# A change to a kernel

A Trainium2 kernel in raw Bass. Each change is traced through the code before it is run; then its result is given, and at the end why.

## The inputs

The reference program's inputs, by name, type and shape:

~~~text
x: float32 [8, 512, 256]
ctx_512: float32 [8, 1024, 128]
L0_attn_conv_w: float32 [256, 1, 3, 3]
L0_attn_pe_w: float32 [256, 256]
L0_attn_qkv_w: float32 [768, 256]
L0_attn_out_w: float32 [256, 256]
L0_xattn_Wk: float32 [256, 256]
L0_xattn_bk: float32 [256]
L0_xattn_Wq: float32 [256, 256]
L0_xattn_bq: float32 [256]
L0_xattn_Wv: float32 [256, 256]
L0_xattn_bv: float32 [256]
L0_xattn_Wck: float32 [128, 256]
L0_xattn_bck: float32 [256]
L0_xattn_Wcq: float32 [256, 256]
L0_xattn_bcq: float32 [256]
L0_xattn_Wcv: float32 [128, 256]
L0_xattn_bcv: float32 [256]
L0_xattn_Wp: float32 [256, 256]
L0_xattn_bp: float32 [256]
L0_ffn_signatures_raw: float32 [64, 256]
L0_ffn_knot_values: float32 [8]
L0_ffn_temperature: float32 [1]
L0_ffn_compress_w1: float32 [256, 64]
L0_ffn_compress_b1: float32 [64]
L0_ffn_compress_w2: float32 [64, 2]
L0_ffn_compress_b2: float32 [2]
L0_ffn_spline_w1: float32 [64, 2, 16]
L0_ffn_spline_b1: float32 [64, 16]
L0_ffn_spline_w2: float32 [64, 16, 1]
L0_ffn_spline_b2: float32 [64, 1]
L0_ffn_directions: float32 [64, 256]
L0_ffn_norm_gamma: float32 [256]
L0_ffn_norm_beta: float32 [256]
L0_ffn_output_scale: float32 [1]
~~~

## The kernel

This version passes the check below. Parts that the changes do not touch are left out, as marked.

~~~python
import concourse.bass as bass
from concourse import mybir
from contextlib import ExitStack
class Steps:
    def __init__(self, sem, per_batch, b):
        self.sem, self.per_batch, self.b, self.n = sem, per_batch, b, 0
    def mark(self, instruction):
        instruction.then_inc(self.sem, 1)
        self.n += 1
    def wait(self, engine):
        engine.wait_ge(self.sem, self.b * self.per_batch + self.n)
    def end(self):
        assert self.n == self.per_batch, (self.n, self.per_batch)
def decoder_layer(nc, x, xT, ctxT, conv_w, peT, qkvT, outT, Wk, bk, Wq, bq, Wv, bv, Wck, bck, Wcq, bcq,
                  Wcv, bcv, Wp, bp, signatures, knots, temperature, cw1, cb1, cw2, cb2, sw1, sb1, sw2, sb2,
                  directions, gamma, beta, output_scale, out):
    fp32 = mybir.dt.float32
    bf16 = mybir.dt.bfloat16
    ALU = mybir.AluOpType
    ACT = mybir.ActivationFunctionType
    AX = mybir.AxisListType
    B, S, D = x.shape
    CC, SC = ctxT.shape[1:]
    H, HD, P = 16, 16, 128
    KD = D // P
    NT = S // P
    NC = SC // P
    RH = S // H
    TILES = signatures.shape[0]
    CL, TPC = 8, TILES // 8
    NK = knots.shape[0]
    HID = cw1.shape[1]
    G = sw1.shape[2]
    SCALE = 1.0 / HD ** 0.5
    SHIFT = 6 * HD
    ROWS = SHIFT + 3
    RUNS = [(0, 3, 0, 0), (3, 2, 1, 0), (5, 1, 2, 0)]
    MASKED = -1.0e30
    EPS = 1e-5
    ST = CL + TILES
    T_W1 = D
    T_B1 = T_W1 + 2 * G
    T_W2 = T_B1 + G
    T_B2 = T_W2 + G
    TABLE = T_B2 + 1
    SELF, CROSS = 0, 1
    GROUP = 32
    ROUNDS = [[(CROSS, 0, 0), (CROSS, 1, 1), (CROSS, 2, 2), (SELF, 0, 3)],
              [(CROSS, 3, 0), (CROSS, 4, 1), (CROSS, 5, 2), (SELF, 1, 3)],
              [(CROSS, 6, 0), (CROSS, 7, 1), (SELF, 2, 3), (SELF, 3, 3)]]
    SCORES = [(CROSS, 0), (CROSS, 1), (CROSS, 2), (CROSS, 3), (CROSS, 4), (SELF, 3), (SELF, 2), (SELF, 1), (SELF, 0),
              (CROSS, 5), (CROSS, 6), (CROSS, 7)]
    FIRST_SCORES = [(SELF, j) for j in range(4)] + [(CROSS, j) for j in range(8)]
    SELF_MAXIMA = 9
    GROUP_TILES = [[(k, t) for r in ROUNDS for k, t, g in r if g == group] for group in range(4)]
    UNITS = 10
    PART_BUFS = 4
    FIRST = 1
    PV_FIRST = 5
    DVE_STEPS = 100
    SIG_STEPS = 20
    POOL_STEPS = 4
    ctx = ExitStack()
    with ctx:
        def sb(name, shape, dt=fp32):
            return ctx.enter_context(nc.sbuf_tensor(name, shape, dt))
        def sem(name):
            return ctx.enter_context(nc.semaphore(name))
# ... lines 69 to 72 left out
        wq_sb, wk_sb, wv_sb = sb("wq_sb", [P, KD, D]), sb("wk_sb", [P, KD, D]), sb("wv_sb", [P, KD, D])
        wcq_sb, wck_sb, wcv_sb = sb("wcq_sb", [P, KD, D]), sb("wck_sb", [P, D]), sb("wcv_sb", [P, D])
        wp_sb = sb("wp_sb", [P, KD, D])
        bq_col, bk_col = sb("bq_col", [P, KD]), sb("bk_col", [P, KD])
        bcq_col, bck_col = sb("bcq_col", [P, KD]), sb("bck_col", [P, KD])
# ... lines 78 to 97 left out
        featB = sb("featB", [P, KD, S])
        x_res = sb("x_res", [P, NT, D])
# ... lines 100 to 106 left out
        q_self, k_self = sb("q_self", [P, H, S], bf16), sb("k_self", [P, H, S], bf16)
        q_cross, k_cross = sb("q_cross", [P, H, S], bf16), sb("k_cross", [P, H, SC], bf16)
# ... lines 109 to 115 left out
        work = sb("work", [P, 6144])
# ... lines 117 to 130 left out
        parts = work[:, 0:3072].bitcast(bf16).rearrange("p (a s n) -> p a s n", a=PART_BUFS, s=3)
# ... lines 132 to 134 left out
        N = NT * ST
        def piece(i, n, t=NT):
            return work[:, 512 * i:512 * i + n].rearrange("p (t n) -> p t n", t=t)
# ... lines 138 to 150 left out
        bank = ctx.enter_context(nc.psum_tensor("bank", [P, 8, 512], fp32))
        def bankb(i, n=1):
            return bank[:, i:i + n, :].rearrange("p a n -> p (a n)").bitcast(bf16)
        waited = {e: sem(f"waited_{n}") for n, e in (("pe", nc.tensor), ("dve", nc.vector), ("pool", nc.gpsimd), ("sp", nc.sync))}
        w_in, x_in, xn_in, ctx_in = sem("w_in"), sem("x_in"), sem("xn_in"), sem("ctx_in")
        const_ready, init_step = sem("const_ready"), sem("init_step")
# ... lines 157 to 162 left out
        n1_step, p1_ready, p1_tr, p1_evac = sem("n1_step"), sem("p1_ready"), sem("p1_tr"), sem("p1_evac")
        o1_mm, o1_evac = sem("o1_mm"), sem("o1_evac")
        feat_tr, feat_evac = sem("feat_tr"), sem("feat_evac")
        out_mm, res_done = sem("out_mm"), sem("res_done")
        ln_stats, ln_rstd, ln_done = sem("ln_stats"), sem("ln_rstd"), sem("ln_done")
        pj_mm, pj_hi, pj_rest, pj_mid, pj_parts = (sem(n) for n in ("pj_mm", "pj_hi", "pj_rest", "pj_mid", "pj_parts"))
        stack_in = [sem("stack_in_self"), sem("stack_in_cross")]
        qk1_out = [sem(f"qk1_out{i}") for i in range(4)]
        parts_out = [sem(f"parts_out{i}") for i in range(PART_BUFS)]
        vj_mm, vj_evac = sem("vj_mm"), sem("vj_evac")
        s_mm, max_done = sem("s_mm"), sem("max_done")
        cross_max, q1_ready = sem("cross_max"), sem("q1_ready")
        parts_ready = [sem("parts_self"), sem("parts_cross")]
        max_tr = [sem("max_tr_self"), sem("max_tr_cross")]
        max_rows, m_step = sem("max_rows"), sem("m_step")
        sT_mm, pT_ready = sem("sT_mm"), sem("pT_ready")
# ... lines 179 to 183 left out
        out_dma = sem("out_dma")
        def own_wait(engine):
            engine.sem_inc(waited[engine], 1)
        def wide(w):
            return w.rearrange("(k p) n -> p k n", p=P)
# ... lines 189 to 197 left out
                   (cb1_col[:], cb1.rearrange("(p o) -> p o", o=1)), (cw2_sb[:], cw2),
                   (cb2_row[:], cb2.partition_broadcast(P)), (table[:, 0:D], directions),
                   (table[:, T_W1:T_B1], sw1.rearrange("t i g -> t (i g)")), (table[:, T_B1:T_W2], sb1),
                   (table[:, T_W2:T_B2], sw2.rearrange("t g o -> t (g o)")), (table[:, T_B2:TABLE], sb2)]
        W_IN = 16 * len(weights)
        unit_list = [(k_cross, 0, 0), (k_cross, 1, 0), (k_cross, 0, S), (k_cross, 1, S),
                     (q_self, 0, 0), (q_self, 1, 0), (k_self, 0, 0), (k_self, 1, 0), (q_cross, 0, 0), (q_cross, 1, 0)]
        unit_bias = [bck_col, bck_col, bck_col, bck_col, bq_col, bq_col, bk_col, bk_col, bcq_col, bcq_col]
        CTX_UNITS = 4
        SELF_UNITS = range(4, 8)
        STACK_IN = (16 * len(RUNS) * len(SELF_UNITS), 16 * len(RUNS) * (UNITS - len(SELF_UNITS)))
        PAIRS, CTX_PAIRS = (NT + NC) // 2, NC // 2
        HT = H // KD
        def parts_stored(b, u):
            per_batch = len(range(u % PART_BUFS, UNITS, PART_BUFS))
            return (b * per_batch + u // PART_BUFS + 1) * 16
        qk_dram = nc.dram_tensor("qk_dram", (2 * KD, P, S), bf16, kind="Internal").ap()
        parts_dram = nc.dram_tensor("parts_dram", (UNITS, 3, P, S), bf16, kind="Internal").ap()
        block = ctx.enter_context(nc.Block())
        @block.sync
        def _(sp):
            for primed in (qk1_in, out_dma):
                sp.sem_inc(primed, FIRST)
            for dst, src in weights:
                sp.dma_start(dst, src).then_inc(w_in, 16)
            def load_x(b):
                sp.wait_ge(conv_done, FIRST + b * KD)
                for k in range(KD):
                    sp.dma_start(xT_pad[:, k, 1:S + 1], xT[b, k * P:(k + 1) * P, :]).then_inc(x_in, 16)
            def chunks(b):
                sp.wait_ge(sT_mm, FIRST + b * H * 8)
                own_wait(nc.sync)
                sp.wait_ge(s_mm, FIRST + b * H * 12)
                own_wait(nc.sync)
                for i in range(2 * KD):
                    sp.wait_ge(qk_evac, b * 2 * KD + i + 1)
                    sp.dma_start(qk_dram[i], qk_nat[:, i, :]).then_inc(qk1_out[i], 16)
                for i in range(2 * KD):
                    sp.wait_ge(qk1_out[i], b * 16 + 16)
                    dst = (q1_chunks if i < KD else k1T)[0:HD, 8 * (i % KD):8 * (i % KD) + 8, :]
                    sp.dma_start(dst, qk_dram[i].rearrange("(c j) s -> j c s", j=HD)).then_inc(qk1_in, 16)
            def batch(b, last=False):
                sp.wait_ge(vj_mm, FIRST + b * PAIRS)
                own_wait(nc.sync)
                sp.wait_ge(pj_mm, FIRST + b * UNITS)
                own_wait(nc.sync)
                sp.dma_start(ctx_sb[:], ctxT[b]).then_inc(ctx_in, 16)
                sp.wait_ge(ln_done, FIRST + b * 4)
                sp.dma_start(x_res[:], x[b].rearrange("(t p) d -> p t d", p=P)).then_inc(xn_in, 16)
                if not last:
                    load_x(b + 1)
                sp.wait_ge(s1_mm, (b + 1) * H * NT)
                own_wait(nc.sync)
                for u in range(UNITS + 1):
                    if u < UNITS:
                        sp.wait_ge(pj_parts, b * UNITS + u + 1)
                        sp.dma_start(parts_dram[u].rearrange("s p n -> p s n"), parts[:, u % PART_BUFS]).then_inc(parts_out[u % PART_BUFS], 16)
                    if u > 0:
                        stack, m, c0 = unit_list[u - 1]
                        sp.wait_ge(parts_out[(u - 1) % PART_BUFS], parts_stored(b, u - 1))
                        for group, n, q_part, k_part in RUNS:
                            dst = stack[HD * group:HD * (group + n), HT * m:HT * (m + 1), c0:c0 + S]
                            if stack is q_self or stack is q_cross:
                                dst = dst.rearrange("p h n -> p (h n)")
                                src = parts_dram[u - 1, q_part].rearrange("(j h) n -> j (h n)", h=HT).unsqueeze(0).broadcast_to([n, HD, HT * S])
                            else:
                                src = parts_dram[u - 1, k_part:k_part + n].rearrange("s (j h) n -> (s j) h n", h=HT)
                            sp.dma_start(dst, src).then_inc(stack_in[SELF if u - 1 in SELF_UNITS else CROSS], 16)
                if not last:
                    chunks(b + 1)
                sp.wait_ge(ln_done, FIRST + 4 * (b + 1))
                sp.dma_start(out[b].rearrange("(t p) d -> p t d", p=P), y_sb[:]).then_inc(out_dma, 16)
            sp.wait_ge(const_ready, 1)
            load_x(0)
            chunks(0)
            with sp.Fori(0, B - 1) as b:
                batch(b)
            batch(B - 1, last=True)
            sp.wait_ge(out_dma, FIRST + 16 * B)
        @block.gpsimd
        def _(pool):
# ... lines 279 to 281 left out
            def init(ins):
                ins.then_inc(init_step, 1)
                n[0] += 1
                pool.wait_ge(init_step, n[0])
# ... lines 286 to 312 left out
            def first_values(b):
                pool.wait_ge(v_evac, b * 2 + 2)
                own_wait(nc.gpsimd)
                for q in range(4):
                    for a in range(4):
                        src = v_nat[RH * q:RH * (q + 1), :, :].rearrange("p g (t a j) -> p g t a j", t=4, a=4)[:, :, :, a, :]
                        dst = v1[RH * a:RH * (a + 1), :, :, :].rearrange("p (g q) t j -> p g q t j", q=4)[:, :, q]
                        nc.gpsimd.tensor_copy(dst, src).then_inc(v1_ready, 1)
                pool.wait_ge(v1_ready, (b + 1) * 16)
                own_wait(nc.gpsimd)
            def batch(b, last=False):
                def rstd(k):
                    pool.wait_ge(ln_stats, b * 16 + 4 * k + 4)
                    own_wait(nc.gpsimd)
                    nc.gpsimd.tensor_scalar(ln_var[:], mv[:, :, 1], EPS, None, ALU.add).then_inc(pool_step, 1)
                    pool.wait_ge(pool_step, b * POOL_STEPS + k + 1)
                    nc.gpsimd.tensor_tensor(ln_r[:], ln_var[:], minus_half[:], ALU.pow).then_inc(ln_rstd, 1)
# ... lines 330 to 375 left out
        def _(act):
# ... lines 377 to 380 left out
            def first_qk(b, *tiles):
                for i in tiles:
                    act.wait_ge(qk_mm, b * 2 * KD + i + 1)
                    if i == 0:
                        act.wait_ge(qk1_in, FIRST + b * 16 * 2 * KD)
                    nc.scalar.copy(qk_nat[:, i, :], bank[:, 6 + i % 2, :]).then_inc(qk_evac, 1)
            def first_v(b):
                for i in range(2):
                    act.wait_ge(v_mm, b * 2 + i + 1)
                    nc.scalar.copy(v_nat[:, 2 * i:2 * i + 2, :].rearrange("p a n -> p (a n)"), bank[:, 4 + i, :]).then_inc(v_evac, 1)
            def first_queries(b):
                act.wait_ge(qk1_in, FIRST + (b + 1) * 16 * 2 * KD)
                for q in range(4):
                    nc.scalar.copy(q1T[0:HD, S * 4 * q:S * 4 * (q + 1)].rearrange("p (s c) -> p c s", c=16),
                                   q1_chunks[:, :, P * q:P * (q + 1)]).then_inc(q1_ready, 1)
            def batch(b, last=False):
                def exp1(h, p):
                    u = b * H + h
                    act.wait_ge(s1_neg, u + 1)
                    if not (isinstance(h, int) and h == 0):
                        act.wait_ge(p1_tr, FIRST + u - 1)
                    for t in range(NT):
                        nc.scalar.activation(e1[:, p, t, :], s1[:, p, t, :], ACT.Exp, bias=neg1[:, p, t:t + 1],
                                             scale=SCALE, accum_out=den1[:, p, t:t + 1]).then_inc(e1_ready, 1)
                def evac1(h):
                    u = b * H + h
                    act.wait_ge(p1_tr, FIRST + u + 1)
                    act.wait_ge(o1_mm, FIRST + u)
                    for i in range(2):
                        nc.scalar.copy(p1T[:, 2 * i:2 * i + 2, :].rearrange("p a n -> p (a n)"), bankb(4 + i)).then_inc(p1_evac, 1)
# ... lines 411 to 418 left out
                evac1(H - 1)
                def features(k, dst, src):
                    act.wait_ge(feat_tr, b * 4 + k + 1)
                    nc.scalar.copy(dst[:].rearrange("p k n -> p (k n)"), src).then_inc(feat_evac, 1)
                def high(u):
                    m = unit_list[u][1]
                    act.wait_ge(pj_mm, FIRST + b * UNITS + u + 1)
                    if u == 0:
                        act.wait_ge(pv_mm, PV_FIRST + b * 4 * H)
                    elif u >= PART_BUFS:
                        act.wait_ge(parts_out[u % PART_BUFS], parts_stored(b, u - PART_BUFS))
                    nc.scalar.activation(parts[:, u % PART_BUFS, 0, :], bank[:, 4 + u % 4, :], ACT.Identity,
                                         bias=unit_bias[u][:, m:m + 1], scale=1.0).then_inc(pj_hi, 1)
                def middle(u):
                    act.wait_ge(pj_rest, b * UNITS + u + 1)
                    nc.scalar.copy(parts[:, u % PART_BUFS, 1, :], rest[:, u % 3, :]).then_inc(pj_mid, 1)
                features(0, featA, bankb(3))
                high(0)
                for u in range(1, UNITS):
                    if u == CTX_UNITS:
                        middle(u - 1)
                        features(1, featB, bank[:, 0:2, :].rearrange("p a n -> p (a n)"))
                        high(u)
                    else:
                        high(u)
                        middle(u - 1)
                middle(UNITS - 1)
                def probabilities(kind, h, p):
                    n = b * H + h
                    for u in range(4):
                        act.wait_ge(sT_mm, FIRST + n * 8 + 4 * kind + u + 1)
                        c = 2 + 2 * (u % 2)
                        if kind == SELF:
                            nc.scalar.activation(pT_self[p][:, u, P * u:S], bank[:, c, 0:S - P * u], ACT.Exp,
                                                 scale=SCALE).then_inc(pT_ready, 1)
                        else:
                            nc.scalar.activation(pT_cross[:, 2 * u:2 * u + 2, :], bank[:, c:c + 2, :], ACT.Exp,
                                                 scale=SCALE).then_inc(pT_ready, 1)
                def groups(h):
                    act.wait_ge(pv_mm, PV_FIRST + (b * H + h) * 4 + 4)
                    nc.scalar.copy(o_groups, bank[:, 6, :]).then_inc(pv_evac, 1)
                def head(h, p):
                    probabilities(SELF, h, p)
                    groups(h - 1)
                    probabilities(CROSS, h, p)
                probabilities(SELF, 0, 0)
                probabilities(CROSS, 0, 0)
                with act.Fori(0, H // 2 - 1) as i:
                    for n in range(2):
                        head(i * 2 + (n + 1), (n + 1) % 2)
                head(H - 1, 1)
                groups(H - 1)
# ... lines 471 to 474 left out
                features(3, featB, bank[:, 2:4, :].rearrange("p a n -> p (a n)"))
                act.wait_ge(route_mm, b + 1)
                nc.scalar.activation(gate_in.rearrange("p (t n) -> p t n", t=NT), bank[:, 0, 0:N].rearrange("p (t n) -> p t n", t=NT),
                                     ACT.Exp, scale=temp[:, 2:3]).then_inc(gate_exp, 1)
                act.wait_ge(gelu_in, b + 1)
                nc.scalar.activation(hT, bank[0:HID, 1, :], ACT.Gelu, bias=cb1_col[:, 0:1], scale=1.0).then_inc(gelu_done, 1)
                if not last:
                    first_qk(b + 1, 2, 3)
                    first_queries(b + 1)
                act.wait_ge(comp_b, b + 1)
                nc.scalar.activation(comp, comp_in, ACT.Tanh).then_inc(comp_done, 1)
                act.wait_ge(expert_tr, b + 1)
                nc.scalar.copy(expertT, bank[0:TILES, 3, :]).then_inc(expert_evac, 1)
            first_qk(0, 0, 1, 2, 3)
# ... lines 489 to 494 left out
        def _(dve):
# ... lines 496 to 501 left out
            def link(ins):
                ins.then_inc(sig_ready, 1)
                setup[0] += 1
                dve.wait_ge(sig_ready, setup[0])
# ... lines 506 to 510 left out
            SIG_NAT = setup[0]
# ... lines 512 to 525 left out
            def convolve(b):
                dve.wait_ge(x_in, b * 16 * KD + 16 * KD)
                for k in range(KD):
                    nc.vector.tensor_scalar(xs[:, k, :], xT_pad[:, k, 0:S], conv_sb[:, k, 0:1], None, ALU.mult).then_inc(conv_step, 1)
                    dve.wait_ge(conv_step, (b * KD + k) * 2 + 1)
                    nc.vector.scalar_tensor_tensor(xs[:, k, :], xT_pad[:, k, 1:S + 1], conv_sb[:, k, 1:2],
                                                   xs[:, k, :], ALU.mult, ALU.add).then_inc(conv_step, 1)
                    dve.wait_ge(conv_step, (b * KD + k) * 2 + 2)
                    nc.vector.scalar_tensor_tensor(xs[:, k, :], xT_pad[:, k, 2:S + 2], conv_sb[:, k, 2:3],
                                                   xs[:, k, :], ALU.mult, ALU.add).then_inc(conv_done, 1)
            def add_position(b):
                dve.wait_ge(pe_mm, b * KD + KD)
                for k in range(KD):
                    nc.vector.tensor_tensor(xs[:, k, :], bank[:, 4 + k, :], xs[:, k, :], ALU.add).then_inc(xs_ready, 1)
            def batch(b, last=False):
                st = Steps(dve_step, DVE_STEPS, b)
                def do(ins):
                    st.mark(ins)
                    st.wait(dve)
                def layernorm(k, src, dst):
                    for t in range(NT):
                        st.mark(nc.vector.bn_stats(stats[:, t, :], src[:, t, :]))
                    st.wait(dve)
                    own_wait(nc.vector)
                    for t in range(NT):
                        nc.vector.bn_aggr(mv[:, t, :], stats[:, t, :]).then_inc(ln_stats, 1)
                    dve.wait_ge(ln_stats, b * 16 + 4 * k + 4)
                    dve.wait_ge(ln_rstd, b * 4 + k + 1)
                    for t in range(NT):
                        ins = nc.vector.tensor_scalar(dst[:, t, :], src[:, t, :], mv[:, t, 0:1], ln_r[:, t:t + 1],
                                                      ALU.subtract, ALU.mult)
                        if t < NT - 1:
                            st.mark(ins)
                        else:
                            ins.then_inc(ln_done, 1)
                    st.wait(dve)
                    dve.wait_ge(ln_done, FIRST + b * 4 + k + 1)
                def scores1(h, p):
                    u = b * H + h
                    for t in range(NT):
                        dve.wait_ge(s1_mm, u * 4 + t + 1)
                        nc.vector.tensor_scalar(s1[:, p, t, :], bank[:, t, :], 1.0, None, ALU.mult, ALU.max,
                                                accum_out=max1[:, p, t:t + 1]).then_inc(s1_evac, 1)
                    dve.wait_ge(s1_evac, u * 4 + 4)
                    nc.vector.tensor_scalar(neg1[:, p, :], max1[:, p, :], -SCALE, None, ALU.mult).then_inc(s1_neg, 1)
                def norm1(h, p):
                    u = b * H + h
                    dve.wait_ge(e1_ready, u * 4 + 4)
                    nc.vector.tensor_copy(denb1[:, p, :], den1[:, p, :]).then_inc(n1_step, 1)
                    dve.wait_ge(n1_step, u * 2 + 1)
                    nc.vector.reciprocal(rden1[:, p, :], denb1[:, p, :]).then_inc(n1_step, 1)
                    dve.wait_ge(n1_step, u * 2 + 2)
                    for t in range(NT):
                        nc.vector.tensor_scalar(e1[:, p, t, :], e1[:, p, t, :], rden1[:, p, t:t + 1], None,
                                                ALU.mult).then_inc(p1_ready, 1)
                def out1(h):
                    u = b * H + h
                    dve.wait_ge(o1_mm, FIRST + u + 1)
                    nc.vector.tensor_copy(o_nat[:, :, bass.ts(h, HD)],
                                          bank[:, 6, 0:NT * HD].rearrange("p (t j) -> p t j", t=NT)).then_inc(o1_evac, 1)
                scores1(0, 0)
                scores1(1, 1)
# ... lines 588 to 596 left out
                out1(H - 1)
                def remainder(u):
                    m = unit_list[u][1]
                    dve.wait_ge(pj_hi, b * UNITS + u + 1)
                    if u >= 3:
                        dve.wait_ge(pj_parts, b * UNITS + u - 2)
                    nc.vector.scalar_tensor_tensor(rest[:, u % 3, :], bank[:, 4 + u % 4, :], unit_bias[u][:, m:m + 1],
                                                   parts[:, u % PART_BUFS, 0, :], ALU.add, ALU.subtract).then_inc(pj_rest, 1)
                def lowest(u):
                    dve.wait_ge(pj_mid, b * UNITS + u + 1)
                    nc.vector.tensor_tensor(parts[:, u % PART_BUFS, 2, :], rest[:, u % 3, :], parts[:, u % PART_BUFS, 1, :],
                                            ALU.subtract).then_inc(pj_parts, 1)
                def values(i):
                    dve.wait_ge(vj_mm, FIRST + b * PAIRS + i + 1)
                    row, t = (bcv_row, NT + 2 * i) if i < CTX_PAIRS else (bv_row, 2 * (i - CTX_PAIRS))
                    nc.vector.tensor_tensor(v_all[:, t:t + 2, :, 0:HD], bank[:, 2 + i % 2, :].rearrange("p (t h j) -> p t h j", t=2, h=H),
                                            row[:].rearrange("p (h j) -> p h j", h=H).unsqueeze(1).broadcast_to([P, 2, H, HD]),
                                            ALU.add).then_inc(vj_evac, 1)
                remainder(0)
                remainder(1)
                lowest(0)
                dve.wait_ge(xn_in, b * 16 + 16)
                for i in range(2):
                    dve.wait_ge(out_mm, b * 4 + i + 1)
                    nc.vector.tensor_tensor(x_res[:, 2 * i:2 * i + 2, :].rearrange("p a n -> p (a n)"),
                                            x_res[:, 2 * i:2 * i + 2, :].rearrange("p a n -> p (a n)"), bank[:, i, :],
                                            ALU.add).then_inc(res_done, 1)
                dve.wait_ge(res_done, b * 2 + 2)
                layernorm(0, x_res, x_res)
                for u in range(2, CTX_UNITS):
                    remainder(u)
                    lowest(u - 1)
                lowest(CTX_UNITS - 1)
                for i in range(CTX_PAIRS):
                    values(i)
                remainder(CTX_UNITS)
                for u in range(CTX_UNITS + 1, UNITS):
                    remainder(u)
                    lowest(u - 1)
                lowest(UNITS - 1)
                for i in range(CTX_PAIRS, PAIRS):
                    values(i)
                def maxima(h, p, i, order=SCORES):
                    kind, j = order[i]
                    n = b * H + h
                    if kind == SELF and j == (3 if order is SCORES else 0):
                        dve.wait_ge(parts_ready[SELF], FIRST + n)
                    if kind == CROSS and j == 0 and order is SCORES:
                        dve.wait_ge(cross_max, FIRST + n - 1)
                    dve.wait_ge(s_mm, FIRST + n * 12 + i + 1)
                    if kind == SELF:
                        nc.vector.tensor_reduce(max_self[:, j:j + 1], bank[:, i % 2, 0:P * (j + 1)], AX.X, ALU.max).then_inc(max_done, 1)
                    else:
                        nc.vector.tensor_reduce(max_half[:, p, j // 2, j % 2:j % 2 + 1], bank[:, i % 2, :], AX.X, ALU.max).then_inc(max_done, 1)
                def cross_top(h, p):
                    n = b * H + h
                    dve.wait_ge(max_done, n * 12 + 12)
                    dve.wait_ge(parts_ready[CROSS], FIRST + n)
                    nc.vector.tensor_tensor(max_cross[:], max_half[:, p, :, 0], max_half[:, p, :, 1], ALU.max).then_inc(cross_max, 1)
                def put_rows(kind, h):
                    dve.wait_ge(max_tr[kind], FIRST + b * H + h + 1)
                    stack = q_self if kind == SELF else q_cross
                    nc.vector.tensor_copy(stack[SHIFT:ROWS, h, :], bankb(7)[0:3, S * kind:S * (kind + 1)]).then_inc(max_rows, 1)
                def finish(h):
                    n = b * H + h
                    dve.wait_ge(o_mm, n + 1)
                    o = bank[:, 6, 0:NT * 2 * (HD + 1)].rearrange("p (t k j) -> p t k j", t=NT, k=2)
                    nc.vector.reciprocal(rec[:], o[:, :, :, HD]).then_inc(y_step, 1)
                    dve.wait_ge(y_step, n * 2 + 1)
                    nc.vector.tensor_tensor(y_tmp[:], o[:, :, :, 0:HD], rec[:].unsqueeze(3).broadcast_to([P, NT, 2, HD]),
                                            ALU.mult).then_inc(y_done, 1)
                    dve.wait_ge(y_done, FIRST + n + 1)
                    nc.vector.tensor_tensor(y_sb[:, :, bass.ts(h, HD)], y_tmp[:, :, 0, :], y_tmp[:, :, 1, :],
                                            ALU.add).then_inc(y_step, 1)
                def head(h, p, first=False, last=False):
                    def next_maxima(*places):
                        if not last:
                            for i in places:
                                maxima(h + 1, 1 - p, i)
                    next_maxima(0)
                    cross_top(h, p)
                    next_maxima(1, 2, 3)
                    put_rows(CROSS, h)
                    next_maxima(4, 5, 6, 7, 8, 9, 10)
                    if not first:
                        finish(h - 1)
                    if not last:
                        put_rows(SELF, h + 1)
                    next_maxima(11)
# ... lines 686 to 697 left out
                def over_tiles(row):
                    return row[:].unsqueeze(1).broadcast_to([P, NT, D])
# ... lines 700 to 724 left out
                def first_max(values, eq, pick):
                    do(nc.vector.tensor_reduce(top, values, AX.X, ALU.max))
                    do(nc.vector.tensor_tensor(eq, values, top.unsqueeze(2).broadcast_to([P, NT, CL]), ALU.is_equal))
                    do(nc.vector.tensor_tensor(eq, eq, first_weight[:].unsqueeze(1).broadcast_to([P, NT, CL]), ALU.mult))
                    do(nc.vector.tensor_reduce(best, eq, AX.X, ALU.max))
                    do(nc.vector.tensor_tensor(pick, eq, best.unsqueeze(2).broadcast_to([P, NT, CL]), ALU.is_equal))
# ... lines 731 to 748 left out
                def column(i):
                    return comp[:, :, i:i + 1].broadcast_to([P, NT, G])
# ... lines 751 to 775 left out
        def _(pe):
# ... lines 777 to 788 left out
            def project(dst, lhsT, rhs, tiles=KD):
                for k in range(tiles):
                    last = mm(dst, lhsT(k), rhs(k), start=(k == 0), stop=(k == tiles - 1))
                return last
            def position(b):
                pe.wait_ge(conv_done, FIRST + b * KD + KD)
                for m in range(KD):
                    project(bank[:, 4 + m, :], lambda k: pe_sb[:, k, P * m:P * (m + 1)], lambda k: xs[:, k, :]).then_inc(pe_mm, 1)
            def first_qk(b, *tiles):
                for i in tiles:
                    if i >= 2:
                        pe.wait_ge(qk_evac, b * 2 * KD + i - 1)
                    project(bank[:, 6 + i % 2, :], lambda k: qkv_sb[:, k, P * i:P * (i + 1)], lambda k: xs[:, k, :]).then_inc(qk_mm, 1)
            def first_v(b):
                for i in range(NT):
                    last = project(bank[:, 4 + i // 2, D * (i % 2):D * (i % 2 + 1)], lambda k: xs[:, k, P * i:P * (i + 1)],
                                   lambda k: qkv_sb[:, k, 2 * D:3 * D])
                    if i % 2:
                        last.then_inc(v_mm, 1)
            def batch(b, last_batch=False):
                def scores1(h, static):
                    u = b * H + h
                    for t in range(NT):
                        if not static:
                            pe.wait_ge(s1_evac, u * 4 + (t - 3))
                        mm(bank[:, t, :], q1T[:, bass.ds(h * S + P * t, P)],
                           k1T[:, :, bass.ts(h, RH)], start=True, stop=True).then_inc(s1_mm, 1)
                def transpose1(h, p):
                    u = b * H + h
                    pe.wait_ge(p1_evac, FIRST + u * 2)
                    for t in range(NT):
                        pe.wait_ge(p1_ready, FIRST + u * 4 + t + 1)
                        for j in range(4):
                            last = nc.tensor.transpose(bankb(4, 2)[:, S * j + P * t:S * j + P * (t + 1)],
                                                       e1[:, p, t, P * j:P * (j + 1)], identb[:])
                    last.then_inc(p1_tr, 1)
                def pv1(h):
                    u = b * H + h
                    pe.wait_ge(p1_evac, FIRST + u * 2 + 2)
                    pe.wait_ge(o1_evac, FIRST + u)
                    for t in range(NT):
                        for j in range(4):
                            last = mm(bank[:, 6, HD * t:HD * (t + 1)], p1T[:, j, P * t:P * (t + 1)], v1[:, h, j, :],
                                      start=(j == 0), stop=(j == 3))
                    last.then_inc(o1_mm, 1)
# ... lines 834 to 841 left out
                def head1(h, p):
                    if not (isinstance(h, int) and h == H - 1):
                        scores1(h + 1, False)
                    pv1(h - 2)
                    transpose1(h - 1, 1 - p)
# ... lines 847 to 860 left out
                def token_out(w):
                    for t in range(NT):
                        last = project(bank[:, t // 2, D * (t % 2):D * (t % 2 + 1)], lambda k: featA[:, k, P * t:P * (t + 1)],
                                       lambda k: w[:, k, :])
                        if t % 2:
                            last.then_inc(out_mm, 1)
                def to_features(src, first_bank):
                    for t in range(NT):
                        for k in range(KD):
                            last = nc.tensor.transpose(bank[:, first_bank + k, P * t:P * (t + 1)], src[:, t, P * k:P * (k + 1)], ident[:])
                    last.then_inc(feat_tr, 1)
                def unit(u):
                    stack, m, c0 = unit_list[u]
                    if u >= 4:
                        pe.wait_ge(pj_rest, b * UNITS + u - 3)
                    dst = bank[:, 4 + u % 4, :]
                    if u < CTX_UNITS:
                        mm(dst, wck_sb[:, P * m:P * (m + 1)], ctx_sb[:, c0:c0 + S], start=True, stop=True).then_inc(pj_mm, 1)
                    else:
                        w = (wq_sb, wk_sb, wcq_sb)[(u - CTX_UNITS) // 2]
                        project(dst, lambda k: w[:, k, P * m:P * (m + 1)], lambda k: featB[:, k, :]).then_inc(pj_mm, 1)
                def values(i):
                    if i >= 2:
                        pe.wait_ge(vj_evac, b * PAIRS + i - 1)
                    for half in range(2):
                        dst = bank[:, 2 + i % 2, D * half:D * (half + 1)]
                        if i < CTX_PAIRS:
                            t = 2 * i + half
                            last = mm(dst, ctx_sb[:, P * t:P * (t + 1)], wcv_sb[:], start=True, stop=True)
                        else:
                            t = 2 * (i - CTX_PAIRS) + half
                            last = project(dst, lambda k: featB[:, k, P * t:P * (t + 1)], lambda k: wv_sb[:, k, :])
                    last.then_inc(vj_mm, 1)
                pe.wait_ge(ctx_in, b * 16 + 16)
                unit(0)
                unit(1)
                pe.wait_ge(feat_evac, b * 4 + 1)
                token_out(out_sb)
                unit(2)
                unit(3)
                values(0)
                values(1)
                pe.wait_ge(ln_done, FIRST + b * 4 + 1)
                to_features(x_res, 0)
                values(2)
                values(3)
                pe.wait_ge(feat_evac, b * 4 + 2)
                for u in range(CTX_UNITS, UNITS):
                    unit(u)
                for i in range(CTX_PAIRS, PAIRS):
                    values(i)
                def scores(h, i, order=SCORES, static=False):
                    kind, j = order[i]
                    if not (static and i < 2):
                        pe.wait_ge(max_done, (b * H + h) * 12 + i - 1)
                    if kind == SELF:
                        n = P * (j + 1)
                        mm(bank[:, i % 2, 0:n], q_self[0:SHIFT, h, P * j:n], k_self[0:SHIFT, h, 0:n], start=True, stop=False)
                        mm(bank[:, i % 2, P * j:n], identb[:], mask_q[:], start=False, stop=True).then_inc(s_mm, 1)
                    else:
                        mm(bank[:, i % 2, :], q_cross[0:SHIFT, h, P * (j // 2):P * (j // 2 + 1)],
                           k_cross[0:SHIFT, h, S * (j % 2):S * (j % 2 + 1)], start=True, stop=True).then_inc(s_mm, 1)
                def max_transpose(kind, h):
                    n = b * H + h
                    pe.wait_ge(parts_ready[kind], FIRST + n + 1)
                    pe.wait_ge(max_rows, FIRST + n * 2 + kind)
                    for t in range(NT):
                        last = nc.tensor.transpose(bankb(7)[0:3, S * kind + P * t:S * kind + P * (t + 1)],
                                                   max_parts[:, kind, t, :], identb[:])
                    last.then_inc(max_tr[kind], 1)
                def scoresT(kind, h, u, static=False):
                    n = b * H + h
                    if u == 0:
                        pe.wait_ge(max_rows, FIRST + n * 2 + kind + 1)
                    if not (static and kind == SELF and u < 2):
                        pe.wait_ge(pT_ready, n * 8 + 4 * kind + u - 1)
                    c = 2 + 2 * (u % 2)
                    if kind == SELF:
                        w = S - P * u
                        mm(bank[:, c, 0:w], k_self[0:ROWS, h, P * u:P * (u + 1)], q_self[0:ROWS, h, P * u:S], start=True, stop=False)
                        mm(bank[:, c, 0:P], identb[:], mask_k[:], start=False, stop=True).then_inc(sT_mm, 1)
                    else:
                        for i in range(2):
                            t = 2 * u + i
                            last = mm(bank[:, c + i, :], k_cross[0:ROWS, h, P * t:P * (t + 1)], q_cross[0:ROWS, h, :], start=True, stop=True)
                        last.then_inc(sT_mm, 1)
# ... lines 947 to 962 left out
                def sum_groups(h):
                    pe.wait_ge(pv_evac, b * H + h + 1)
                    w = 2 * (HD + 1)
                    for t in range(NT):
                        last = mm(bank[:, 6, w * t:w * (t + 1)], o_groups[:, P * t:P * (t + 1)], gather_groups[:],
                                  start=True, stop=True)
                    last.then_inc(o_mm, 1)
                def head(h, p, first=False, last=False):
                    def next_scores(*places):
                        if not last:
                            for i in places:
                                scores(h + 1, i)
                    def outputs(r):
                        if not first:
                            pv(h - 1, 1 - p, r)
                    scoresT(SELF, h, 0, first)
                    next_scores(0)
                    scoresT(SELF, h, 1, first)
                    next_scores(1)
                    outputs(0)
                    next_scores(2)
                    scoresT(SELF, h, 2, first)
                    next_scores(3)
                    outputs(1)
                    max_transpose(CROSS, h)
                    scoresT(SELF, h, 3, first)
                    next_scores(4)
                    outputs(2)
                    next_scores(5)
                    scoresT(CROSS, h, 0)
                    next_scores(6, 7)
                    scoresT(CROSS, h, 1)
                    next_scores(8, 9)
                    scoresT(CROSS, h, 2)
                    next_scores(10)
                    if not first:
                        sum_groups(h - 1)
                    if not last:
                        max_transpose(SELF, h + 1)
                    scoresT(CROSS, h, 3)
                    next_scores(11)
                pe.wait_ge(stack_in[SELF], (b + 1) * STACK_IN[SELF])
                pe.wait_ge(vj_evac, (b + 1) * PAIRS)
                for i in range(4):
                    scores(0, i, FIRST_SCORES, static=True)
                pe.wait_ge(stack_in[CROSS], (b + 1) * STACK_IN[CROSS])
                for i in range(4, 12):
                    scores(0, i, FIRST_SCORES)
                max_transpose(SELF, 0)
                head(0, 0, first=True)
                with pe.Fori(0, H // 2 - 1) as i:
                    for p in range(2):
                        head(i * 2 + (p + 1), (p + 1) % 2)
                head(H - 1, 1, last=True)
                for r in range(len(ROUNDS)):
                    pv(H - 1, 1, r)
                sum_groups(H - 1)
# ... lines 1020 to 1034 left out
                last.then_inc(route_mm, 1)
                project(bank[0:HID, 1, :], lambda k: cw1_sb[:, k, :], lambda k: featB[:, k, :]).then_inc(gelu_in, 1)
                if not last_batch:
                    first_qk(b + 1, 2, 3)
# ... lines 1039 to 1042 left out
                pe.wait_ge(expert_ready, b * NT + NT)
                own_wait(nc.tensor)
                for t in range(NT):
                    last = nc.tensor.transpose(bank[0:TILES, 3, P * t:P * (t + 1)], expert[:, t, :], ident[:])
# ... lines 1047 to 1063 left out
_OUT = ((8, 512, 256), "float32")
def kernel(**inputs):
# ... lines 1066 to 1070 left out
    def attn(n):
        return given["L0_attn_" + n]
# ... lines 1073 to 1085 left out
    args = [nc.dram_tensor(n, a.shape, mybir.dt.from_np(a.dtype), kind="ExternalInput").ap() for n, a in arrays.items()]
    out = nc.dram_tensor("out", _OUT[0], mybir.dt.float32, kind="ExternalOutput").ap()
# ... lines 1088 to 1090 left out
~~~

## The check

Each version is built for the chip and then run in the instruction-level simulator with its race detector on. The run must end, and the outputs must be finite and agree with the reference within bounds. A version can fail by a data race, a semaphore race, a deadlock, NaN or inf, wrong values, a read of memory that it has not written, or a refusal by the build. The simulator fills memory that was never written with NaN and refuses most reads of bytes that still belong to an earlier tile.

## Change 1, to the kernel above

~~~diff
--- before.py
+++ after.py
@@ -43,7 +43,7 @@
     T_W2 = T_B1 + G
     T_B2 = T_W2 + G
     TABLE = T_B2 + 1
-    SELF, CROSS = 0, 1
+    SELF, CROSS, LATER = 0, 1, 2
     GROUP = 32
     ROUNDS = [[(CROSS, 0, 0), (CROSS, 1, 1), (CROSS, 2, 2), (SELF, 0, 3)],
               [(CROSS, 3, 0), (CROSS, 4, 1), (CROSS, 5, 2), (SELF, 1, 3)],
@@ -166,7 +166,7 @@
         out_mm, res_done = sem("out_mm"), sem("res_done")
         ln_stats, ln_rstd, ln_done = sem("ln_stats"), sem("ln_rstd"), sem("ln_done")
         pj_mm, pj_hi, pj_rest, pj_mid, pj_parts = (sem(n) for n in ("pj_mm", "pj_hi", "pj_rest", "pj_mid", "pj_parts"))
-        stack_in = [sem("stack_in_self"), sem("stack_in_cross")]
+        stack_in = [sem("stack_in_self"), sem("stack_in_cross"), sem("stack_in_later")]
         qk1_out = [sem(f"qk1_out{i}") for i in range(4)]
         parts_out = [sem(f"parts_out{i}") for i in range(PART_BUFS)]
         vj_mm, vj_evac = sem("vj_mm"), sem("vj_evac")
@@ -201,11 +201,12 @@
                    (table[:, T_W2:T_B2], sw2.rearrange("t g o -> t (g o)")), (table[:, T_B2:TABLE], sb2)]
         W_IN = 16 * len(weights)
         unit_list = [(k_cross, 0, 0), (k_cross, 1, 0), (k_cross, 0, S), (k_cross, 1, S),
-                     (q_self, 0, 0), (q_self, 1, 0), (k_self, 0, 0), (k_self, 1, 0), (q_cross, 0, 0), (q_cross, 1, 0)]
-        unit_bias = [bck_col, bck_col, bck_col, bck_col, bq_col, bq_col, bk_col, bk_col, bcq_col, bcq_col]
+                     (q_self, 0, 0), (k_self, 0, 0), (q_cross, 0, 0), (q_self, 1, 0), (k_self, 1, 0), (q_cross, 1, 0)]
+        unit_bias = [bck_col] * 4 + [bq_col, bk_col, bcq_col] * 2
         CTX_UNITS = 4
-        SELF_UNITS = range(4, 8)
-        STACK_IN = (16 * len(RUNS) * len(SELF_UNITS), 16 * len(RUNS) * (UNITS - len(SELF_UNITS)))
+        unit_in = [stack_in[CROSS]] * 4 + [stack_in[SELF], stack_in[SELF], stack_in[CROSS]] + [stack_in[LATER]] * 3
+        def stacks_loaded(b, group):
+            return (b + 1) * 16 * len(RUNS) * unit_in.count(stack_in[group])
         PAIRS, CTX_PAIRS = (NT + NC) // 2, NC // 2
         HT = H // KD
         def parts_stored(b, u):
@@ -248,21 +249,26 @@
                     load_x(b + 1)
                 sp.wait_ge(s1_mm, (b + 1) * H * NT)
                 own_wait(nc.sync)
-                for u in range(UNITS + 1):
-                    if u < UNITS:
-                        sp.wait_ge(pj_parts, b * UNITS + u + 1)
-                        sp.dma_start(parts_dram[u].rearrange("s p n -> p s n"), parts[:, u % PART_BUFS]).then_inc(parts_out[u % PART_BUFS], 16)
-                    if u > 0:
-                        stack, m, c0 = unit_list[u - 1]
-                        sp.wait_ge(parts_out[(u - 1) % PART_BUFS], parts_stored(b, u - 1))
-                        for group, n, q_part, k_part in RUNS:
-                            dst = stack[HD * group:HD * (group + n), HT * m:HT * (m + 1), c0:c0 + S]
-                            if stack is q_self or stack is q_cross:
-                                dst = dst.rearrange("p h n -> p (h n)")
-                                src = parts_dram[u - 1, q_part].rearrange("(j h) n -> j (h n)", h=HT).unsqueeze(0).broadcast_to([n, HD, HT * S])
-                            else:
-                                src = parts_dram[u - 1, k_part:k_part + n].rearrange("s (j h) n -> (s j) h n", h=HT)
-                            sp.dma_start(dst, src).then_inc(stack_in[SELF if u - 1 in SELF_UNITS else CROSS], 16)
+                def store(u):
+                    sp.wait_ge(pj_parts, b * UNITS + u + 1)
+                    sp.dma_start(parts_dram[u].rearrange("s p n -> p s n"), parts[:, u % PART_BUFS]).then_inc(parts_out[u % PART_BUFS], 16)
+                def stack_up(u):
+                    stack, m, c0 = unit_list[u]
+                    sp.wait_ge(parts_out[u % PART_BUFS], parts_stored(b, u))
+                    for group, n, q_part, k_part in RUNS:
+                        dst = stack[HD * group:HD * (group + n), HT * m:HT * (m + 1), c0:c0 + S]
+                        if stack is q_self or stack is q_cross:
+                            dst = dst.rearrange("p h n -> p (h n)")
+                            src = parts_dram[u, q_part].rearrange("(j h) n -> j (h n)", h=HT).unsqueeze(0).broadcast_to([n, HD, HT * S])
+                        else:
+                            src = parts_dram[u, k_part:k_part + n].rearrange("s (j h) n -> (s j) h n", h=HT)
+                        sp.dma_start(dst, src).then_inc(unit_in[u], 16)
+                for u in range(UNITS):
+                    store(u)
+                    if 0 < u < UNITS - 2:
+                        stack_up(u - 1)
+                for u in range(UNITS - 3, UNITS):
+                    stack_up(u)
                 if not last:
                     chunks(b + 1)
                 sp.wait_ge(ln_done, FIRST + 4 * (b + 1))
@@ -436,8 +442,8 @@
                 high(0)
                 for u in range(1, UNITS):
                     if u == CTX_UNITS:
+                        features(1, featB, bank[:, 0:2, :].rearrange("p a n -> p (a n)"))
                         middle(u - 1)
-                        features(1, featB, bank[:, 0:2, :].rearrange("p a n -> p (a n)"))
                         high(u)
                     else:
                         high(u)
@@ -461,6 +467,8 @@
                     probabilities(SELF, h, p)
                     groups(h - 1)
                     probabilities(CROSS, h, p)
+                for u in range(UNITS - PART_BUFS, UNITS):
+                    act.wait_ge(parts_out[u % PART_BUFS], parts_stored(b, u))
                 probabilities(SELF, 0, 0)
                 probabilities(CROSS, 0, 0)
                 with act.Fori(0, H // 2 - 1) as i:
@@ -542,7 +550,7 @@
                 def do(ins):
                     st.mark(ins)
                     st.wait(dve)
-                def layernorm(k, src, dst):
+                def layernorm(k, src, dst, meanwhile=None):
                     for t in range(NT):
                         st.mark(nc.vector.bn_stats(stats[:, t, :], src[:, t, :]))
                     st.wait(dve)
@@ -550,6 +558,8 @@
                     for t in range(NT):
                         nc.vector.bn_aggr(mv[:, t, :], stats[:, t, :]).then_inc(ln_stats, 1)
                     dve.wait_ge(ln_stats, b * 16 + 4 * k + 4)
+                    if meanwhile:
+                        meanwhile()
                     dve.wait_ge(ln_rstd, b * 4 + k + 1)
                     for t in range(NT):
                         ins = nc.vector.tensor_scalar(dst[:, t, :], src[:, t, :], mv[:, t, 0:1], ln_r[:, t:t + 1],
@@ -613,8 +623,6 @@
                                             row[:].rearrange("p (h j) -> p h j", h=H).unsqueeze(1).broadcast_to([P, 2, H, HD]),
                                             ALU.add).then_inc(vj_evac, 1)
                 remainder(0)
-                remainder(1)
-                lowest(0)
                 dve.wait_ge(xn_in, b * 16 + 16)
                 for i in range(2):
                     dve.wait_ge(out_mm, b * 4 + i + 1)
@@ -622,19 +630,22 @@
                                             x_res[:, 2 * i:2 * i + 2, :].rearrange("p a n -> p (a n)"), bank[:, i, :],
                                             ALU.add).then_inc(res_done, 1)
                 dve.wait_ge(res_done, b * 2 + 2)
-                layernorm(0, x_res, x_res)
+                def second_unit():
+                    remainder(1)
+                    lowest(0)
+                layernorm(0, x_res, x_res, second_unit)
                 for u in range(2, CTX_UNITS):
                     remainder(u)
                     lowest(u - 1)
                 lowest(CTX_UNITS - 1)
-                for i in range(CTX_PAIRS):
-                    values(i)
+                values(0)
+                values(1)
                 remainder(CTX_UNITS)
                 for u in range(CTX_UNITS + 1, UNITS):
                     remainder(u)
                     lowest(u - 1)
                 lowest(UNITS - 1)
-                for i in range(CTX_PAIRS, PAIRS):
+                for i in range(2, PAIRS):
                     values(i)
                 def maxima(h, p, i, order=SCORES):
                     kind, j = order[i]
@@ -877,7 +888,7 @@
                     if u < CTX_UNITS:
                         mm(dst, wck_sb[:, P * m:P * (m + 1)], ctx_sb[:, c0:c0 + S], start=True, stop=True).then_inc(pj_mm, 1)
                     else:
-                        w = (wq_sb, wk_sb, wcq_sb)[(u - CTX_UNITS) // 2]
+                        w = (wq_sb, wk_sb, wcq_sb)[(u - CTX_UNITS) % 3]
                         project(dst, lambda k: w[:, k, P * m:P * (m + 1)], lambda k: featB[:, k, :]).then_inc(pj_mm, 1)
                 def values(i):
                     if i >= 2:
@@ -893,21 +904,18 @@
                     last.then_inc(vj_mm, 1)
                 pe.wait_ge(ctx_in, b * 16 + 16)
                 unit(0)
-                unit(1)
                 pe.wait_ge(feat_evac, b * 4 + 1)
                 token_out(out_sb)
-                unit(2)
-                unit(3)
+                for u in range(1, CTX_UNITS):
+                    unit(u)
                 values(0)
                 values(1)
                 pe.wait_ge(ln_done, FIRST + b * 4 + 1)
                 to_features(x_res, 0)
-                values(2)
-                values(3)
                 pe.wait_ge(feat_evac, b * 4 + 2)
                 for u in range(CTX_UNITS, UNITS):
                     unit(u)
-                for i in range(CTX_PAIRS, PAIRS):
+                for i in range(2, PAIRS):
                     values(i)
                 def scores(h, i, order=SCORES, static=False):
                     kind, j = order[i]
@@ -1001,16 +1009,21 @@
                         max_transpose(SELF, h + 1)
                     scoresT(CROSS, h, 3)
                     next_scores(11)
-                pe.wait_ge(stack_in[SELF], (b + 1) * STACK_IN[SELF])
+                pe.wait_ge(stack_in[SELF], stacks_loaded(b, SELF))
                 pe.wait_ge(vj_evac, (b + 1) * PAIRS)
                 for i in range(4):
                     scores(0, i, FIRST_SCORES, static=True)
-                pe.wait_ge(stack_in[CROSS], (b + 1) * STACK_IN[CROSS])
+                pe.wait_ge(stack_in[CROSS], stacks_loaded(b, CROSS))
                 for i in range(4, 12):
                     scores(0, i, FIRST_SCORES)
                 max_transpose(SELF, 0)
                 head(0, 0, first=True)
-                with pe.Fori(0, H // 2 - 1) as i:
+                with pe.Fori(0, HT // 2 - 1) as i:
+                    for p in range(2):
+                        head(i * 2 + (p + 1), (p + 1) % 2)
+                pe.wait_ge(stack_in[LATER], stacks_loaded(b, LATER))
+                own_wait(nc.tensor)
+                with pe.Fori(HT // 2 - 1, H // 2 - 1) as i:
                     for p in range(2):
                         head(i * 2 + (p + 1), (p + 1) % 2)
                 head(H - 1, 1, last=True)
~~~

### Trace

1. Hunks in order.
 - `LATER = 2` and a third semaphore `stack_in_later`.
 - `unit_list` and `unit_bias` reordered; `unit_in` and `stacks_loaded` replace `STACK_IN`.
 - SP: the loop is split into `store` and `stack_up`, over `parts`, `parts_dram`, the four stacks, `parts_out` and `stack_in`.
 - ACT: at u == 4, `features(1)` precedes `middle(3)`. Four `parts_out` waits come before `probabilities(SELF, 0, 0)`.
 - DVE: `layernorm` gains `meanwhile`; `remainder(1)` and `lowest(0)` move inside it. `values(2)` and `values(3)` move behind the units.
 - PE: weight choice `% 3`; `unit(1)` moves after `token_out`; `values(2)` and `values(3)` move behind the units. The head loop is split in two with a LATER wait between.

2. Unit tables. KD = 2, H = 16, HT = 8. Units 4..9 are q_self m0, k_self m0, q_cross m0, q_self m1, k_self m1, q_cross m1. `(u - CTX_UNITS) % 3` gives wq, wk, wcq, wq, wk, wcq. The bias list `[bck_col] * 4 + [bq_col, bk_col, bcq_col] * 2` matches. All ten names, m values and offsets agree with the old set.

3. Semaphore totals. `unit_in` has CROSS for units 0-3 and 6 (5), SELF for 4 and 5 (2), LATER for 7-9 (3). Per batch that is 240, 96 and 144. `stack_up` adds 16 for each of three RUNS, so 48 per unit, and the totals agree. `unit_in.count(...)` compares semaphore objects; the same objects are stored, so identity suffices unless equality is unusual, which nothing printed suggests.

4. SP loop by hand. u = 0: store(0). u = 1: store(1), stack_up(0). u = 7: store(7), stack_up(6). u = 8 and 9: stores only. Then stack_up(7), (8), (9). Each unit is stored and stacked once. stack_up(7) waits `parts_out[3]` at (2b+2)*16, and unit 7 is the last user of slot 3. stack_up(8) waits slot 0 at (3b+3)*16, and stack_up(9) slot 1 likewise. Can a wait be met by another store's increments? stack_up(4) runs at u = 5, before store(8) is issued, and stack_up(5) runs at u = 6, before store(9). Each wait is for the full count of everything issued on that semaphore, as the Trainium skill's DMA page requires: only the full increment means landed data.

5. Does PE read heads 8-15 before LATER arrives? `head(h)` also issues `scores(h + 1)` and `max_transpose(SELF, h + 1)`. The first loop is `Fori(0, 3)`: heads 1..6, so scores reach head 7. LATER is then awaited, and `Fori(3, 7)` gives heads 7..14, with head 7 first touching head 8. At i = 3, p = 0: h = 7 and parity 1, as before. Together with head 0 and head 15 all sixteen appear once. `k_cross` m1 (units 1 and 3) is in CROSS, awaited before the cross scores. The split is exact.

6. Do the late DMAs overlap accesses by others? They write `stack[0:96, 8:16, ...]`. `put_rows` writes `stack[SHIFT:ROWS]`, rows 96..98, and PE meanwhile reads heads 0..7. The bytes are disjoint.

7. `parts` lies in `work`, as pT may do (its lines are left out). Formerly the CROSS wait on PE implied that units 8 and 9 were stored. Now ACT waits units 6, 7, 8, 9: slots 2, 3, 0, 1 at 32(b+1), 32(b+1), 48(b+1), 48(b+1). These are each slot's final counts. SP issued those stores after `pj_parts`, so `lowest(9)` has finished as well. ACT's pT writes are ordered after every read of `parts` and `rest`. Next-batch increments of `parts_out` need ACT's own `high(0)`, after these waits, so no semaphore race. If some maximum buffer written by DVE or Pool lay in `work[:, 0:3072]`, cross maxima could now race; its declaration is left out and nothing shown puts it there.

8. PE could now start attention before SP finishes, so what protects PSUM? scoresT uses banks 2-5; units 8 and 9 used banks 4 and 5, unit 6 bank 6, unit 7 bank 7. PE waits `vj_evac` at (b+1)*PAIRS. DVE issues its last `values` after `lowest(9)`, which waited `pj_mid`, which ACT gives after `pj_rest` of unit 9. So both readers of banks 4-7 are complete before `vj_evac` reaches its total. Banks 0 and 1 are covered by `feat_evac` b*4+2. Closed by `pe.wait_ge(vj_evac, (b + 1) * PAIRS)`.

9. Deadlock search in the projection section, b = 0.
 - PE: unit(0), feat_evac 1, token_out, units 1-3, values 0 and 1, ln_done, to_features, feat_evac 2, units 4-9, values 2-5.
 - ACT: features(0), high0, high1, middle0, high2, middle1, high3, middle2, features(1), middle3, high4, high5, middle4, and so on.
 - DVE: remainder0, out_mm adds, statistics, remainder1, lowest0, normalise, remainder2, lowest1, remainder3, lowest2, lowest3, values 0 and 1, remainder4.
 - remainder1 needs high1, which needs unit(1); PE issues it after token_out, with no wait on DVE. lowest0 needs middle0, behind high1; `pj_rest` 1 is given. ln_done follows. `features(1)` needs to_features, needing ln_done: given before lowest3 is reached. middle3 needs `pj_rest` 4, given by remainder3, and lowest3 then proceeds. remainder4 needs high4, which needs unit(4): `pj_rest` 1 and feat_evac 2 are given. high4 needs store(0), which needs `pj_parts` 1. No cycle.

10. Does `features(1)` before `middle(3)` need anything only middle(3) gave? Its reads of banks 0 and 1 follow `feat_tr`; featB's earlier readers are PE matmuls issued before those transposes. `middle(2)` precedes it and `pj_mid` order is intact, since middle(3) still comes next.

11. values. Banks 2 and 3: values(2) waits `vj_evac` b*6+1, given by DVE's values(0) before its unit 4. values(3) waits b*6+2. values(4) needs b*6+3, from DVE's values(2) after lowest9, which does not depend on PE values. ctx_sb is still held: SP reloads it only at `vj_mm` FIRST+b*PAIRS, the whole previous batch. Bank 3 also held the features(0) source, evacuated before token_out.

12. `meanwhile` hazards. `mv` is complete through `ln_stats` before remainder(1). The inserted instructions touch rest[0], rest[1], bank 5 and parts slots 0 and 1, not `mv`, `ln_r` or x_res. They mark no `Steps`, so DVE_STEPS is unchanged. remainder(3) waits `pj_parts` b*10+1, given by lowest(0).

13. Across batches: stack_up in b+1 waits for `s1_mm` of b+1, which PE issues after its LATER wait and all reads of batch b. So stacks, `parts_dram` and the stack_in counts do not mix. `own_wait(nc.tensor)` only increments a bookkeeping semaphore. Every added operand is of a form already legal.

14. Weighing: no fault was found. The riskiest new access is ACT's pT write over `parts` while units 8 and 9 may still be being stored, closed by `act.wait_ge(parts_out[u % PART_BUFS], parts_stored(b, u))`. Next is PE's read of heads 8-15, closed by the LATER wait before head 7. The remaining doubt is buffer placement in the omitted lines. The forecast is a pass.

Verdict before the run: it passes the check (chance of passing: 87 in 100).

### Result

The version passed the check.

## Why change 1 passed

A near version failed with a data race:

~~~text
RaceCondition: Single-core race (core 0)
WRITE(work) without proper synchronization with prior op READ(work) that updates parts_out0 to 48, but this WRITE only waited on parts_out0 >= 32. The prior op is SDMA packets on HWDGE queue of SP (qSPDynamicHW) engines 0,1,2,3,4,5,6,7,8,9,10,11,12,13,14,15 (#76 on engine 0).
Prior Instruction I-243 :  SP DMACopy wait:S[pj_parts]>=R[SP_tmp_240] out=[dt.bfloat16@parts_dram_set+1572864:[[512, 128], [65536, 3], [1, 512]]] in=[dt.bfloat16@work_set:[[12288, 128], [512, 3], [1, 512]]] queue=qSPDynamicHW mode=Copy oob_is_err=True cce_op=AluOpType.bypass single_packet=False ant_dge_precooked=True  update:S[parts_out0]+=16
[cut]
~~~

From that version to this one (the hunks that bear on the fault; 2 others are left out):

~~~diff
--- before.py
+++ after.py
@@ -463,4 +468,6 @@
                     groups(h - 1)
                     probabilities(CROSS, h, p)
+                for u in range(UNITS - PART_BUFS, UNITS):
+                    act.wait_ge(parts_out[u % PART_BUFS], parts_stored(b, u))
                 probabilities(SELF, 0, 0)
                 probabilities(CROSS, 0, 0)
~~~

The weakest place is the reuse of `work`, whose first columns are `parts`. In the kernel before the change, units 8 and 9 were q_cross units. PE's wait on `stack_in[CROSS]` before `head(0, 0, first=True)` therefore implied that their stores had landed before ACT could exponentiate.

After the change, units 7 to 9 count on `stack_in[LATER]`, awaited only before head 7. That protection is gone for the early heads.

The near version shows the gap. Its message names an SP DMA that reads `work` and raises `parts_out0` to 48, with output offset 1572864 = 8 × 3 × 128 × 512, so this is the store of unit 8 from slot 0. The racing WRITE had waited only for `parts_out0 >= 32`, which is what `high(8)` asks through `parts_stored(b, 4)` at b = 0. The writer is likely an ACT activation in `probabilities`; the message excerpt does not name it, and the placement of pT is left out.

The passing version adds `act.wait_ge(parts_out[u % PART_BUFS], parts_stored(b, u))` for units 6 to 9, giving 32, 32, 48 and 48 in the first batch. The deciding rule is the message's: the write must be ordered behind the read, here behind the count that the read produces, by its own engine's wait or, as before the change, through another engine's. The Trainium skill's DMA page agrees that only the full increment means a DMA has finished. A simulator pass settles nothing about the chip.

The trace in hindsight. The forecast was right. Step 7 decided it: it saw that the old CROSS wait had covered units 8 and 9, and that ACT's new waits at 48(b+1) replace it. Step 7 rested on left-out lines for the place of pT in `work`; the message shows that some write which had waited for only 32 does hit bytes that the unit 8 store reads. The pass settles, for the simulator, its open doubt about maximum buffers in `work` and the deadlock search of step 9. Step 13 leans on partly left-out `scores1` calls. What `own_wait(nc.tensor)` protects is not shown by any run, since the near version's printed message concerns only `work`.

To carry over. When a wait on loaded data is split so that part of it comes later, check which buffer reuse the old full wait also protected, here the `parts` slots in `work`, and that the new writer waits for each slot's last store.
